# A change to a kernel

A Trainium2 kernel in raw Bass. Each change is traced through the code before it is run; then its result is given, and at the end why.

## The inputs

From the reference program:

~~~python
kernel_name = 'mk_xattn_seq_d2_seqx_r8_60ec42'
~~~

The reference program's inputs, by name, type and shape:

~~~text
x: float32 [8, 256, 256]
ctx_2048: float32 [8, 1601, 256]
mask_BxS2_bf1: bool [8, 1601]
L0_xattn_Wq: float32 [256, 256]
L0_xattn_Wk: float32 [256, 256]
L0_xattn_Wv: float32 [256, 256]
L0_xattn_Wo: float32 [256, 256]
L0_xattn_ln_gamma: float32 [256]
L0_xattn_ln_beta: float32 [256]
L0_xattn_gate: float32 [1]
L1_xattn_ln1_w: float32 [256]
L1_xattn_ln1_b: float32 [256]
L1_xattn_q_w: float32 [256, 256]
L1_xattn_q_b: float32 [256]
L1_xattn_k_w: float32 [256, 256]
L1_xattn_k_b: float32 [256]
L1_xattn_v_w: float32 [256, 256]
L1_xattn_v_b: float32 [256]
L1_xattn_cproj_w: float32 [256, 256]
L1_xattn_cproj_b: float32 [256]
L1_xattn_ln2_w: float32 [256]
L1_xattn_ln2_b: float32 [256]
L1_xattn_fc_w: float32 [256, 1024]
L1_xattn_fc_b: float32 [1024]
L1_xattn_proj_w: float32 [1024, 256]
L1_xattn_proj_b: float32 [256]
~~~

## The kernel

This version passes the check below. Parts that the changes do not touch are left out, as marked.

~~~python
from contextlib import ExitStack
import concourse.bass as bass
from concourse import mybir
F32 = mybir.dt.float32
BF16 = mybir.dt.bfloat16
ALU = mybir.AluOpType
ACT = mybir.ActivationFunctionType
AX = mybir.AxisListType
P = 128
B, T, S, D, H, DH, FF = 8, 256, 1601, 256, 16, 16, 1024
NT = -(-S // P)
LAST = S - (NT - 1) * P
FULL = (NT - 1) * P
CH = D // P
TT = T // P
HG = 4
NG = H // HG
VW = DH + 1
FT = FF // P
PARTS = ((0, 0), (0, 1), (1, 0), (1, 1), (0, 2), (2, 0))
RP = len(PARTS) * DH
RA = RP + 1
RB = RA + 3
CW = 401
CS = 400
LN_EPS = 1e-5
MASKED = -3.0e38
GELU_A, GELU_B = 0.7978845608028654, 0.044715
UNITS = NG * NT
SLOTS = 3
VISITS = NT // 2 + 1
LOOPS = 6
DOUBLES = ({6, 7, 12, 15, 17, 23, 28, 33, 39, 41, 45, 51},
           {5, 7, 12, 14, 19, 23, 25, 30, 37, 40, 44, 49})
EARLY = 6
for doubles in DOUBLES:
    assert all(sum(n - 5 <= u < n + 8 for u in doubles) == 3 for n in (13, 26, 39))
    assert sum(u < 8 for u in doubles) == 2 and sum(u >= 47 for u in doubles) == EARLY - 5
MAXIMA_AT = {9: ("MX", 1), 22: ("MX", 2), 35: ("MX", 3), 48: ("MX", 4)}
PREP0_FIRST_AT = {10: ("T", 0), 11: ("T", 1), 12: ("T", 2), 13: ("T", 3), 14: ("T", 4), 15: ("T", 5), 16: ("T", 6),
                  17: ("K", 0, 0), 18: ("K", 0, 1), 19: ("K", 0, 2), 20: ("K", 0, 3), 21: ("XT",), 23: ("Q",),
                  25: ("K", 1, 0), 28: ("K", 1, 1), 33: ("K", 1, 2), 36: ("K", 1, 3),
                  31: ("V", 0), 38: ("V", 1), 40: ("V", 2), 43: ("V", 3), 45: ("V", 4), 49: ("V", 5), 51: ("V", 6)}
PREP0_AT = {3: ("T", 0), 6: ("T", 1), 8: ("T", 2), 10: ("T", 3), 11: ("T", 4), 12: ("K", 0, 0), 14: ("T", 5),
            15: ("K", 0, 1), 16: ("T", 6), 17: ("K", 0, 2), 18: ("XT",), 20: ("K", 0, 3), 23: ("Q",),
            25: ("K", 1, 0), 27: ("K", 1, 1), 31: ("V", 0), 33: ("K", 1, 2), 36: ("K", 1, 3), 38: ("V", 1),
            40: ("V", 2), 43: ("V", 3), 45: ("V", 4), 49: ("V", 5), 51: ("V", 6)}
PREP1_AT = {1: ("T", 0), 2: ("T", 1), 3: ("T", 2), 4: ("T", 3), 6: ("T", 4), 8: ("T", 5), 11: ("T", 6),
            14: ("K", 0, 0), 16: ("K", 0, 1), 18: ("K", 0, 2), 19: ("XT",), 20: ("K", 0, 3), 23: ("Q",),
            25: ("K", 1, 0), 28: ("K", 1, 1), 30: ("K", 1, 2), 33: ("K", 1, 3), 36: ("V", 0), 38: ("V", 1),
            40: ("V", 2), 43: ("V", 3), 45: ("V", 4), 49: ("V", 5), 51: ("V", 6)}
POST0_AT = {5: ("WO", 0), 7: ("WO", 1)}
POST1_AT = {5: ("WO", 0), 7: ("WO", 1), 10: ("HT",), 12: ("FC", 0), 17: ("FC", 1), 27: ("FC", 2), 32: ("FC", 3),
            37: ("PJ", 0), 41: ("PJ", 1)}
APPLY_AT = {0: 0, 1: 1, 4: 2, 5: 3, 7: 4, 8: 5, 11: 6}
STATS_AT = {31: 0, 32: 1, 34: 2, 36: 3, 38: 4, 40: 5, 44: 6}
CTX_LOAD_AT = (43, 23)
FIRST = ([("XT",)] + [("T", k) for k in range(7)] + [("K", 0, c) for c in range(4)]
         + [("Q",), ("V", 0), ("V", 1), ("V", 2), ("V", 3), ("V", 4), ("K", 1, 0), ("K", 1, 1), ("MX", NG), ("V", 5),
            ("K", 1, 2), ("K", 1, 3), ("V", 6)])
FIRST_CHUNKS = {("MX", NG): range(16), ("V", 5): range(16, 18), ("K", 1, 2): range(18, 20),
                ("K", 1, 3): range(20, 21), ("V", 6): range(21, 16 + EARLY)}
FETCHES = ((slice(0, 8), 2), (slice(8, 12), 3), (slice(12, 16), 4))
class Block:
    def __init__(self, n0, i, prep, prep_b, post, post_b):
        self.n0, self.i, self.par = n0, i, n0 % 2
        self.n = n0 + 2 * i
        self.prep, self.prep_b, self.post, self.post_b = prep, prep_b, post, post_b
        self.attends = 0 <= n0 < 16
        at = {}
        if self.attends:
            at.update({u: m for u, m in MAXIMA_AT.items() if n0 < 15 or m[1] < NG})
        if n0 < 0:
            at.update(enumerate(FIRST))
        for more in ({None: {}, 0: {0: PREP0_FIRST_AT, 2: PREP0_AT}.get(n0, {}), 1: PREP1_AT}[prep],
                     {None: {}, 0: POST0_AT, 1: POST1_AT}[post]):
            assert not set(at) & set(more)
            at.update(more)
        self.pieces = [at[u] for u in sorted(at)]
        self.at = {u: at[u] for u in sorted(at)}
        self.misc0 = 0
    def misc(self, piece):
        return self.misc0 + self.pieces.index(piece)
    def outstanding(self, piece):
        if self.attends:
            return 0
        saver = [{"K": 0, "Q": 0, "WO": 0, "PJ": 0, "MX": 0, "XT": 1, "HT": 1}.get(p[0], 2) for p in self.pieces]
        at = n = self.pieces.index(piece)
        while n and saver[n - 1] == saver[at]:
            n -= 1
        return min(at - n, 2)
    def group(self, g):
        return 4 * self.n + g
    def split(self, o):
        return 9 * (self.n + 1) + o
    def split_ever(self, o):
        return self.n0 >= 0 or o >= 2
    def split_buffer(self, o):
        return (9 * (self.n0 + 1) + o) % 2
    def split_uses(self, o):
        return 9 * self.i + (9 * (self.n0 + 1) + o) // 2
    def uses_through(self, o, buf):
        s = 9 * (self.n0 + 1) + o
        last = s if s % 2 == buf else s - 1
        return 9 * self.i + last // 2 + 1
ORDER = {-1: (0, 0, None, 0), 0: (0, 1, None, 0), 1: (1, 0, 0, 0), 2: (0, 2, 0, 1), 3: (1, 1, 1, 0),
         14: (1, 7, 0, 7), 15: (None, 0, 1, 6), 16: (None, 0, 1, 7)}
def make_block(n0, i):
    prep, pb, post, qb = ORDER[n0]
    at_zero = {n: Block(n, 0, *ORDER[n]) for n in ORDER}
    count = {n: len(b.pieces) for n, b in at_zero.items()}
    blk = Block(n0, i, prep, pb + i, post, qb + i)
    per_loop = count[2] + count[3]
    if n0 <= 3:
        blk.misc0 = sum(count[n] for n in range(-1, n0)) + per_loop * i
    else:
        blk.misc0 = sum(count[n] for n in range(-1, 2)) + per_loop * LOOPS + sum(count[n] for n in range(14, n0))
    return blk
def walk(engine, visit):
    for n0 in (-1, 0, 1):
        visit(make_block(n0, 0))
    with engine.Fori(0, LOOPS) as i:
        for n0 in (2, 3):
            visit(make_block(n0, i))
    for n0 in (14, 15, 16):
        visit(make_block(n0, 0))
def split_no(piece):
    return 4 if piece[0] == "Q" else piece[2] + 5 * piece[1]
def chunk_cols(c):
    return 4 * P if c < 3 else LAST
def unit_chunks(blk, u):
    if blk.n0 < 0:
        return [(NG + c // 16, c % 16) for c in FIRST_CHUNKS.get(blk.at[u], ())]
    if not blk.attends:
        return []
    doubles = DOUBLES[blk.prep == 1]
    first = 16 + EARLY + u + sum(d < u for d in doubles)
    every = range(first, first + 1 + (u in doubles))
    return [(c // 16, c % 16) for c in every if blk.n0 < 15 or c // 16 < NG]
def tile_pair(k):
    return range(2 * k, min(2 * k + 2, NT))
def slot(u):
    return (u + (u >= 2) + (u >= NT + 2)) % SLOTS
def slot_before(u):
    earlier = [v - UNITS for v in range(UNITS)] + list(range(u))
    return next(v for v in reversed(earlier) if slot(v % UNITS) == slot(u))
def ends_visit(u):
    return u % NT % 2 == 0
def visits_through(u):
    return VISITS * (u // NT) + (u % NT + 1) // 2 + 1
def tile_rows(j):
    return P if j < NT - 1 else LAST
def build(nc, x, ctx, mask, Wq0, Wk0, Wv0, Wo0, gamma0, beta0, gate, ln1_w, ln1_b, q_w, q_b, k_w, k_b, v_w, v_b,
          o_w, o_b, ln2_w, ln2_b, fc_w, fc_b, pj_w, pj_b, out):
    scr_k = nc.dram_tensor("scr_k", [CH, 3, P, S], BF16, kind="Internal").ap()
    scr_q = nc.dram_tensor("scr_q", [3, CH, P, T], BF16, kind="Internal").ap()
    scr_max = nc.dram_tensor("scr_max", [2, 3 * HG * TT, P], BF16, kind="Internal").ap()
    scr_mask = nc.dram_tensor("scr_mask", [B, S], BF16, kind="Internal").ap()
    scr_ones = nc.dram_tensor("scr_ones", [P, 3 * 8], BF16, kind="Internal").ap()
    scr_vb = nc.dram_tensor("scr_vb", [D], F32, kind="Internal").ap()
    scr_row = nc.dram_tensor("scr_row", [2, D], F32, kind="Internal").ap()
    es = ExitStack()
    with es:
        def sb(name, shape, dt=F32):
            return es.enter_context(nc.sbuf_tensor(name, shape, dt))
        def sem(name):
            return es.enter_context(nc.semaphore(name))
# ... lines 168 to 184 left out
        ctxn = sb("ctxn", [P, NT, D])
# ... lines 186 to 189 left out
        kst = sb("kst", [RB, H, S], BF16)
        qst = sb("qst", [RB, H, T], BF16)
# ... lines 192 to 218 left out
        p_sc = es.enter_context(nc.psum_tensor("p_sc", [P, 2, 512], F32))
        p_mx = es.enter_context(nc.psum_tensor("p_mx", [P, 2, 2, 512], F32))
        p_acc = es.enter_context(nc.psum_tensor("p_acc", [P, 512], F32))
        p_misc = es.enter_context(nc.psum_tensor("p_misc", [P, 512], F32))
# ... lines 223 to 263 left out
        ctx_in = sem("ctx_in")
# ... lines 265 to 268 left out
        ctx_rstd = sem("ctx_rstd")
        ctx_normed = sem("ctx_normed")
# ... lines 271 to 289 left out
        LOADED, RAW_LOADED = 16 * (7 + 5 + 2 * HG + 3), 16 * 6
        early_ones = max_parts
        def hold(engine, signal, value):
            if not isinstance(value, int):
                value = engine.to_reg(value)
            engine.wait_ge(const_made, 1)
            engine.wait_ge(signal, value)
        def attended_batch(blk):
            return {0: 0, 1: 1, 2: blk.i, 3: blk.i + 2, 14: 6, 15: 7}[blk.n0]
        def next_ctx(blk):
            if blk.n0 == 3:
                j = blk.i + 3
                return (j - j // B).with_bounds(min_val=2, max_val=B - 1)
            return {-1: 1, 0: 0, 1: 2, 2: blk.i + 1}[blk.n0]
        def next_prep_b(blk):
            return blk.i + (2 if blk.n0 == 1 else 3)
        def ctx_load(sp, blk_b, after_misc):
            if after_misc is not None:
                hold(sp, misc_ready, after_misc)
            sp.dma_start(ctxn[:, 0:NT - 1, :], ctx[blk_b, 0:FULL, :].rearrange("(p j) d -> p j d", j=NT - 1)
                         ).then_inc(ctx_in, 16)
            sp.dma_start(ctxn[0:LAST, NT - 1, :], ctx[blk_b, FULL:S, :]).then_inc(ctx_in, 16)
        @block.sync
        def _(sp):
# ... lines 314 to 333 left out
            with nc.allow_non_contiguous_dma(reason="a bias spread over the heads' rows, once"):
                for q in range(HG):
                    sp.dma_start(wo[1][32 * q:32 * q + DH, :, :],
                                  o_w.rearrange("(g q d) e -> q d g e", q=HG, d=DH)[q]).then_inc(loaded, 16)
                    sp.dma_start(vb_pad[1][32 * q:32 * q + DH, :],
                                  v_b.rearrange("(g q d) -> q d g", q=HG, d=DH)[q]).then_inc(loaded, 16)
            sp.dma_start(pj_bias[:, :], pj_b.unsqueeze(0).broadcast_to([P, D])).then_inc(loaded, 16)
            sp.dma_start(tgate, gate.unsqueeze(0).broadcast_to([P, 1])).then_inc(loaded, 16)
# ... lines 342 to 346 left out
            with nc.allow_non_contiguous_dma(reason="a vector from columns, once"):
                sp.dma_start(scr_vb.rearrange("(c p) -> p c", p=P), cols[:, 39:41]).then_inc(vb_moved, 16)
                sp.wait_ge(vb_moved, 16)
                for q in range(HG):
                    sp.dma_start(vb_pad[0][32 * q:32 * q + DH, :],
                                 scr_vb.rearrange("(g q d) -> q d g", q=HG, d=DH)[q]).then_inc(vb_moved, 16)
            sp.wait_ge(mask_stored, 16)
            def place_bias_rows():
                sp.wait_ge(row_saved, 2)
                for l in range(2):
                    sp.dma_start(wo[l][DH:DH + 1, 0, :], bias_row[:, l, :]).then_inc(rows_placed, 16)
            def split_out(blk, piece):
                o = split_no(piece)
                buf = blk.split_buffer(o)
                first = blk.n0 < 0
                hold(sp, low_ready, blk.split(o) + 1)
                if piece[0] == "Q":
                    if not first:
                        for k in range(3):
                            hold(sp, q_in[k], 96 * (blk.n + 1))
                    sp.dma_start(scr_q.rearrange("k m r t -> r k m t"),
                                 parts[buf][:, :, :].rearrange("r k (m t) -> r k m t", m=CH)
                                 ).then_inc(parts_out[buf], 16)
                else:
                    m, c = piece[1:]
                    if not first:
                        for k in ((0,), (1, 2))[m]:
                            hold(sp, k_in[k], 112 * (blk.n + 1))
                    w = chunk_cols(c)
                    sp.dma_start(scr_k[m].rearrange("k r s -> r k s")[:, :, 512 * c:512 * c + w],
                                 parts[buf][:, :, 0:w]).then_inc(parts_out[buf], 16)
            def fetch_keys(n, blk, k, blk_b, first):
                hs, groups = FETCHES[k]
                for buf in range(2):
                    hold(sp, parts_out[buf], 16 * blk.uses_through(3 if k == 0 else 8, buf))
                if not first:
                    hold(sp, scores_ready, 104 * (n - 1) + 26 * groups)
                nh, m = hs.stop - hs.start, hs.start // 8
                rows = slice(DH * hs.start - P * m, DH * hs.stop - P * m)
                for j, (_, kp) in enumerate(PARTS):
                    sp.dma_start(kst[DH * j:DH * j + DH, hs, :], scr_k[m, kp, rows].rearrange("(h d) s -> d h s", d=DH)
                                 ).then_inc(k_in[k], 16)
                sp.dma_start(kst[RP:RP + 1, hs, :], scr_mask[blk_b].unsqueeze(0).unsqueeze(0).broadcast_to([1, nh, S])
                             ).then_inc(k_in[k], 16)
            def fetch_queries(blk, k):
                hs, _ = FETCHES[k]
                for buf in range(2):
                    hold(sp, parts_out[buf], 16 * blk.uses_through(4 if k == 0 else 8, buf))
                m = hs.start // 8
                rows = slice(DH * hs.start - P * m, DH * hs.stop - P * m)
                for j, (qp, _) in enumerate(PARTS):
                    sp.dma_start(qst[DH * j:DH * j + DH, hs, :], scr_q[qp, m, rows].rearrange("(h d) t -> d h t", d=DH)
                                 ).then_inc(q_in[k], 16)
            def maxima_move(blk, g):
                G = blk.group(g)
                slot = g % 2
                hold(sp, misc_saved, blk.misc(("MX", g)) + 1)
                if blk.n0 > 0 or (blk.n0 == 0 and g >= 2):
                    hold(sp, max_in, 16 * (G - 1))
                sp.dma_start(scr_max[slot], max_rows[:, :]).then_inc(max_out, 16)
                hold(sp, max_out, 16 * (G + 1))
                heads = slice(HG * (g % NG), HG * (g % NG) + HG)
                sp.dma_start(qst[RA:RB, heads, :].rearrange("k h t -> k (h t)"),
                             scr_max[slot].rearrange("(k a) t -> k (a t)", k=3)).then_inc(max_in, 16)
            def visit(blk):
                n = blk.n
                if blk.n0 == 0:
                    place_bias_rows()
                if 0 <= blk.n0 < 16:
                    maker = Block(blk.n0 - 1, blk.i, None, 0, None, 0)
                    fetch_keys(n, maker, 2, attended_batch(blk), blk.n0 == 0)
                    fetch_queries(maker, 2)
# ... lines 419 to 421 left out
                for u in units:
                    piece = blk.at.get(u)
                    kind = piece[0] if piece else None
                    if kind in ("K", "Q"):
                        split_out(blk, piece)
                    if piece == ("WO", 1) and blk.post == 0 and blk.prep == 0:
                        hold(sp, misc_saved, blk.misc(piece) + 1)
                        sp.dma_start(xin[1][:, :, :], x[blk.prep_b].rearrange("(p t) d -> p t d", t=TT)
                                     ).then_inc(x_in, 16)
                    if kind == "MX":
                        if blk.post == 1 and piece[1] == NG:
                            hold(sp, y_out, 16 * (blk.post_b + 1))
                        maxima_move(blk, piece[1])
                    if blk.n0 < 14 and (u == CTX_LOAD_AT[blk.par] if blk.attends else piece == ("K", 1, 1)):
                        ctx_load(sp, next_ctx(blk), blk.misc(("T", NT // 2)) + 1)
                    if piece == ("PJ", 1):
                        hold(sp, misc_saved, blk.misc(piece) + 1)
                        sp.dma_start(out[blk.post_b].rearrange("(p t) d -> p t d", t=TT), y[:, :, :]
                                     ).then_inc(y_out, 16)
                    if blk.prep is not None and (u == 26 if blk.attends else piece == ("K", 0, 3)):
                        fetch_keys(n + 1, blk, 0, blk.prep_b, blk.n0 < 0)
                    if blk.prep is not None and (u == 26 if blk.attends else piece == ("Q",)):
                        fetch_queries(blk, 0)
                    if blk.prep is not None and (u == 40 if blk.attends else piece == ("K", 1, 3)):
                        fetch_keys(n + 1, blk, 1, blk.prep_b, blk.n0 < 0)
                        fetch_queries(blk, 1)
            walk(sp, visit)
            sp.wait_ge(y_out, 16 * B)
        def kept_at(blk, prep):
            return xin[0] if blk.n0 == (14 if prep == 1 else 16) else x1_kept
        def gelu_buffers(blk, k):
            if blk.attends:
                return z[:, :, :], z2[:, :, :]
            own = (z[:, :, :], z2[:, :, :], *(rest[:, i, :].rearrange("p (a t) -> p a t", a=2) for i in range(2)))
            return prob[:, k // 2, 2 * (k % 2):2 * (k % 2) + 2, :], own[k]
        def bank(blk, piece):
            at = 0 if blk.attends else blk.pieces.index(piece) % 3
            return p_misc[:, :] if at == 0 else p_sc[:, at - 1, :]
        def gelu_steps(blk, u, after):
            units = list(range(UNITS)) if blk.attends else list(blk.at)
            back = units.index(u) - ((1, 2, 3, 4) if blk.attends else (0, 0, 1, 1))[after]
            piece = blk.at.get(units[back]) if back >= 0 and blk.post == 1 else None
            return [piece[1]] if piece and piece[0] == "FC" else []
        def ctx_apply(engine, blk, js):
            if js[0] == 0:
                hold(engine, ctx_rstd, blk.prep_b + 1)
            for j in js:
                engine.tensor_scalar(ctxn[:, j, :], ctxn[:, j, :], mv[:, j, 0:1], rstd[:, j:j + 1],
                                     ALU.subtract, ALU.mult).then_inc(ctx_normed, 1)
        @block.gpsimd
        def _(pool):
            pool.memset(ctxn[:, NT - 1, :], 0.0).then_inc(const_made, 1)
            pool.memset(early_ones[:, :, :], 1.0).then_inc(const_made, 1)
            pool.memset(ident[:, :], 0.0).then_inc(pool_step, 1)
            pool.memset(ident_h[:, :], 0.0).then_inc(pool_step, 1)
            pool.memset(one_col, 1.0).then_inc(pool_step, 1)
            pool.wait_ge(pool_step, 3)
            for t in (ident, ident_h):
                pool.affine_select(out=t[:, :], in_=t[:, :], compare_op=ALU.not_equal, fill=1.0, base=0,
                                   pattern=[[-1, P]], channel_multiplier=1).then_inc(const_made, 1)
            pool.memset(raw[:, 1536:2560], 0.0).then_inc(const_made, 1)
# ... lines 483 to 488 left out
            for k in range(2):
                pool.memset(vals[k][:, :, :, DH], 1.0).then_inc(const_made, 1)
            pool.wait_ge(pool_step, 4)
            pool.wait_ge(const_made, 12)
            def split_low(blk, piece):
                o = split_no(piece)
                s, buf = blk.split(o), blk.split_buffer(o)
                w = chunk_cols(piece[2]) if piece[0] == "K" else 512
                pool.wait_ge(mid_ready, s + 1)
                pool.tensor_tensor(parts[buf][:, 2, 0:w], rest[:, buf, 0:w], parts[buf][:, 1, 0:w], ALU.subtract
                                   ).then_inc(low_ready, 1)
            def inverse_root(var, dst, b, var_sem, eps_sem, out_sem):
                pool.wait_ge(var_sem, b + 1)
                pool.tensor_tensor(dst, var, ln_eps_col.broadcast_to(list(dst.shape)), ALU.add).then_inc(eps_sem, 1)
                pool.wait_ge(eps_sem, b + 1)
                pool.tensor_tensor(dst, dst, neg_half.broadcast_to(list(dst.shape)), ALU.pow).then_inc(out_sem, 1)
            def cube(blk, k):
                hold(pool, square_ready, 4 * blk.post_b + k + 1)
                pool.tensor_tensor(z2[:, :, :], z2[:, :, :], z[:, :, :], ALU.mult).then_inc(cube_ready, 1)
            def gelu(blk, k):
                hold(pool, tanh_ready, 4 * blk.post_b + k + 1)
                pool.tensor_tensor(g_t[:, 2 * k:2 * k + 2, :], z2[:, :, :], z[:, :, :], ALU.mult).then_inc(gelu_ready, 1)
            def output(G, g):
                pool.wait_ge(den_step, 3 * G + 3)
                pool.tensor_tensor(o_t[:, g, :], o_raw[:, :], o_den[:, :], ALU.mult).then_inc(o_ready, 1)
            def visit(blk):
# ... lines 515 to 517 left out
                for u in units:
                    piece = blk.at.get(u)
                    if blk.prep == 0 and blk.n0 < 2 and u == (7 if blk.attends else -1):
                        inverse_root(mv[:, :, 1], rstd[:, :], blk.prep_b, ctx_var, ctx_eps, ctx_rstd)
                    if blk.n0 in (1, 3) and u == max(STATS_AT) + 2:
                        inverse_root(mv[:, :, 1], rstd[:, :], next_prep_b(blk), ctx_var, ctx_eps, ctx_rstd)
                    if blk.prep == 1 and u == 10:
                        inverse_root(mv2[:, :, 1], rstd2[:, :], blk.prep_b, ln_var[0], ln_eps[0], ln_rstd[0])
                    if blk.prep == 1 and u == 11:
                        pool.tensor_copy(kept_at(blk, blk.prep)[:, :, :], x1[:, :, :]).then_inc(kept, 1)
                    if blk.post == 1 and piece == ("WO", 1):
                        inverse_root(mv2[:, :, 1], rstd2[:, :], blk.post_b, ln_var[1], ln_eps[1], ln_rstd[1])
                        pool.wait_ge(ln_done[1], blk.post_b + 1)
                        pool.tensor_tensor(hid[:, :, :], hid[:, :, :],
                                           pj_bias[:, :].unsqueeze(1).broadcast_to([P, TT, D]), ALU.add
                                           ).then_inc(hid_biased, 1)
                    if blk.n0 == 0 and 8 <= u <= 14:
                        ctx_apply(pool, blk, tile_pair(u - 8))
                    if blk.n0 == 2 and u in APPLY_AT:
                        ctx_apply(pool, blk, tile_pair(APPLY_AT[u]))
                    if blk.attends:
                        for k in gelu_steps(blk, u, 3):
                            gelu(blk, k)
                        for k in gelu_steps(blk, u, 1):
                            cube(blk, k)
                    if blk.attends and u % NT == 2 and (blk.n0 > 0 or u >= NT):
                        output(blk.group(u // NT) - 1, (u // NT - 1) % NG)
                    if piece and piece[0] in ("K", "Q"):
                        split_low(blk, piece)
            walk(pool, visit)
        @block.scalar
        def _(act):
            act.dma_start(mask_u, mask).then_inc(mask_in, 16)
            for k, (dst, src) in enumerate(((wk[0], p_sc[:, 0, :]), (wv[0], p_sc[:, 1, :]), (wq[0], p_mx[:, 0, 0, :]),
                                            (wo[0][:, 0:2, :], p_mx[:, 0, 1, :]), (wo[0][:, 2:4, :], p_mx[:, 1, 0, :]))):
# ... lines 553 to 561 left out
            def save_piece(blk, piece):
# ... lines 563 to 573 left out
                elif kind == "K":
# ... lines 575 to 578 left out
                    act.activation(parts[buf][:, 0, 0:w], res[:, 0:w], ACT.Identity,
                                   bias=kbias[blk.prep][:, piece[1]:piece[1] + 1]).then_inc(high_ready, 1)
                elif kind == "Q":
                    buf = blk.split_buffer(4)
# ... lines 583 to 611 left out
            def square(blk, k):
                zk, tk = gelu_buffers(blk, k)
                act.wait_ge(misc_saved, blk.misc(("FC", k)) + 1)
                if not blk.attends:
                    act.activation(tk, zk, ACT.Square).then_inc(square_ready, 1)
                    return
                act.activation(tk, zk, ACT.Square).then_inc(square_done, 1)
                act.wait_ge(square_done, 4 * blk.post_b + k + 1)
                act.activation(tk, tk, ACT.Identity, bias=one_col, scale=GELU_B).then_inc(square_ready, 1)
            def tanh(blk, k):
                _, tk = gelu_buffers(blk, k)
                act.wait_ge(cube_ready, 4 * blk.post_b + k + 1)
                if not blk.attends:
                    act.activation(tk, tk, ACT.Tanh, scale=GELU_A * GELU_B).then_inc(tanh_ready, 1)
                    return
                act.activation(tk, tk, ACT.Tanh, scale=GELU_A).then_inc(tanh_done, 1)
                act.wait_ge(tanh_done, 4 * blk.post_b + k + 1)
                act.activation(tk, tk, ACT.Identity, bias=one_col).then_inc(tanh_ready, 1)
            def exps(blk, u):
                j, rows = u % NT, tile_rows(u % NT)
                for half in range(2):
                    k = 104 * blk.n + 2 * u + half
                    act.wait_ge(scores_ready, k + 1)
                    if half == 0 and (blk.n0 > 0 or slot_before(u) >= 0):
                        act.wait_ge(weighed, NG * VISITS * blk.n + visits_through(slot_before(u)))
                    act.activation(prob[0:rows, slot(u), 2 * half:2 * half + 2, :].rearrange("p h t -> p (h t)"),
                                   p_sc[0:rows, half, :], ACT.Exp).then_inc(exp_done, 1)
            def save_sums(G, through):
                act.wait_ge(weighed, through)
                if not isinstance(G, int) or G:
                    act.wait_ge(o_ready, G)
                act.activation(o_raw[:, :], p_acc[:, 0:T], ACT.Copy).then_inc(acc_saved, 1)
# ... lines 644 to 671 left out
        def _(dve):
# ... lines 673 to 675 left out
            dve.tensor_copy(raw_o.rearrange("p c g q d -> p (c g q) d")[:, :, 0:DH],
                            raw_wo.rearrange("p c (h d) -> p (c h) d", d=DH)).then_inc(w_padded, 1)
            dve.wait_ge(mask_in, 16)
            for src, dst in ((mask_u[:, 0:FULL].rearrange("b (p j) -> b j p", j=NT - 1),
# ... lines 680 to 684 left out
            def fold_first():
                dve.wait_ge(bias_summed, 1)
                dve.tensor_copy(kbias[0], p_misc[:, 0:2]).then_inc(bias_saved, 1)
                dve.memset(qbias[0], 0.0).then_inc(bias_saved, 1)
                dve.tensor_copy(cols[:, 39:41], p_misc[:, 2:4]).then_inc(bias_saved, 1)
                dve.wait_ge(w_saved, 3)
                for c in range(CH):
                    for w in (wk[0], wv[0]):
                        dve.tensor_scalar(w[:, c, :], w[:, c, :], c_g0[:, c:c + 1], None, ALU.mult
                                          ).then_inc(folded, 1)
                    dve.tensor_scalar(wq[0][:, c, :], wq[0][:, c, :], scale, None, ALU.mult).then_inc(folded, 1)
            def fold_second():
                dve.wait_ge(loaded, LOADED)
# ... lines 698 to 700 left out
                dve.wait_ge(bias_saved, 5)
                dve.tensor_scalar(qbias[1], qbias[1], scale, None, ALU.mult).then_inc(folded, 1)
                for c in range(CH):
                    dve.tensor_scalar(wq[1][:, c, :], wq[1][:, c, :], c_w1[:, c:c + 1], scale, ALU.mult, ALU.mult
# ... lines 705 to 711 left out
            def reduce_chunk(blk, g, c):
                k = 16 * blk.group(g) + c
                dve.wait_ge(chunk_ready, k + 1)
                dve.tensor_reduce(maxes[:, c:c + 1], p_mx[:, c % 2, :, 0:CW], AX.XY, ALU.max).then_inc(chunk_done, 1)
                if c == 15:
                    split_maxima(blk.group(g))
# ... lines 718 to 730 left out
            def divide(G, g, step):
                if step == 0:
                    hold(dve, acc_saved, G + 1)
                    dve.stream_shuffle(o_den[:, :], o_raw[:, :], [DH] * 32).then_inc(den_step, 1)
                    return
                half = slice(P * (step - 1), P * step)
                dve.wait_ge(den_step, 3 * G + 1)
                dve.reciprocal(o_den[:, half], o_den[:, half]).then_inc(den_step, 1)
            def ctx_stat_tiles(blk, js, ahead):
                if js[0] == 0:
                    dve.wait_ge(ctx_in, 32 * (blk.n + 1 + ahead))
                    if blk.n0 < 0:
                        dve.wait_ge(const_made, 1)
                for j in js:
                    ins = dve.bn_stats(st[:, j, :], ctxn[:, j, :])
                if js[-1] == NT - 1:
                    ins.then_inc(ctx_stats, 1)
            def ctx_var_all(b):
                hold(dve, ctx_stats, b + 1)
                for j in range(NT):
                    ins = dve.bn_aggr(mv[:, j, :], st[:, j, :])
                ins.then_inc(ctx_var, 1)
            def ln_rows(k, src, b):
                for t in range(TT):
                    ins = dve.bn_stats(st2[:, t, :], src[:, t, :])
                ins.then_inc(ln_stats[k], 1)
                hold(dve, ln_stats[k], b + 1)
                for t in range(TT):
                    ins = dve.bn_aggr(mv2[:, t, :], st2[:, t, :])
                ins.then_inc(ln_var[k], 1)
            def ln_apply(k, src, b):
                dve.wait_ge(ln_rstd[k], b + 1)
                for t in range(TT):
                    ins = dve.tensor_scalar(normed[:, t, :], src[:, t, :], mv2[:, t, 0:1], rstd2[:, t:t + 1],
                                            ALU.subtract, ALU.mult)
                ins.then_inc(ln_done[k], 1)
            def do_piece(blk, piece):
                kind, m, res = piece[0], blk.misc(piece), bank(blk, piece)
                if kind == "MX":
                    dve.wait_ge(misc_ready, m + 1)
                    if blk.n0 >= 0:
                        dve.wait_ge(max_out, 16 * blk.group(piece[1]))
                    dve.tensor_copy(max_rows[:, :], res[0:24, 0:P // 2].bitcast(BF16)).then_inc(misc_saved, 1)
                elif kind in ("K", "Q"):
                    o = split_no(piece)
                    s, buf = blk.split(o), blk.split_buffer(o)
                    bias = kbias[blk.prep][:, piece[1]:piece[1] + 1] if kind == "K" else None
                    w = chunk_cols(piece[2]) if kind == "K" else 512
                    dve.wait_ge(high_ready, s + 1)
                    if blk.split_ever(o):
                        dve.wait_ge(low_ready, s - 1)
                    if kind == "K":
                        dve.scalar_tensor_tensor(out=rest[:, buf, 0:w], in0=res[:, 0:w], scalar=bias,
                                                 in1=parts[buf][:, 0, 0:w], op0=ALU.add, op1=ALU.subtract
                                                 ).then_inc(misc_saved, 1)
                    else:
                        for c in range(CH):
                            cs = slice(T * c, T * c + T)
                            ins = dve.scalar_tensor_tensor(out=rest[:, buf, cs], in0=res[:, cs],
                                                           scalar=qbias[blk.prep][:, c:c + 1],
                                                           in1=parts[buf][:, 0, cs], op0=ALU.add, op1=ALU.subtract)
                        ins.then_inc(misc_saved, 1)
                    dve.wait_ge(misc_saved, m + 1)
                    dve.tensor_copy(parts[buf][:, 1, 0:w], rest[:, buf, 0:w]).then_inc(mid_ready, 1)
                elif kind == "WO":
                    t, b = piece[1], blk.post_b
                    dve.wait_ge(misc_ready, m + 1)
                    if blk.post == 0:
                        if t == 0 and blk.n0 != 1:
                            dve.wait_ge(kept, b)
                        if blk.n0 == 1:
                            dve.wait_ge(gate_ready, 1)
                        dve.scalar_tensor_tensor(out=x1[:, t, :], in0=res[:, 0:D], scalar=tgate,
                                                 in1=xin[1 - blk.par][:, t, :], op0=ALU.mult, op1=ALU.add
                                                 ).then_inc(misc_saved, 1)
                    else:
                        if t == 0:
                            dve.wait_ge(kept, b + 1)
                        dve.tensor_tensor(hid[:, t, :], res[:, 0:D], kept_at(blk, None)[:, t, :], ALU.add
                                          ).then_inc(misc_saved, 1)
                        if t == 1:
                            dve.wait_ge(misc_saved, m + 1)
                            ln_rows(1, hid, b)
                elif kind == "PJ":
                    t, b = piece[1], blk.post_b
                    dve.wait_ge(misc_ready, m + 1)
                    if t == 0:
                        dve.wait_ge(hid_biased, b + 1)
                        if blk.n0 == 16:
                            dve.wait_ge(y_out, 16 * b)
                    dve.scalar_tensor_tensor(out=y[:, t, :], in0=res[:, 0:D], scalar=0.5, in1=hid[:, t, :],
                                             op0=ALU.mult, op1=ALU.add).then_inc(misc_saved, 1)
            def visit(blk):
                if not blk.attends and blk.prep == 0:
                    ctx_stat_tiles(blk, range(NT), 1)
                    ctx_var_all(blk.prep_b)
                    fold_first()
                    ctx_apply(dve, blk, range(NT))
                if blk.n0 == 16:
                    for step in range(3):
                        divide(blk.group(0) - 1, NG - 1, step)
                for u in (range(UNITS) if blk.attends else list(blk.at)):
                    piece = blk.at.get(u)
                    cs = unit_chunks(blk, u)
                    if blk.attends and piece and piece[0] == "MX":
                        do_piece(blk, piece)
                    for g, c in cs:
                        reduce_chunk(blk, g, c)
                    divides = blk.attends and (blk.n0 > 0 or u >= NT)
                    if divides and u % NT in (1, 2):
                        divide(blk.group(u // NT) - 1, (u // NT - 1) % NG, u % NT)
                    if blk.n0 == 0:
                        if u <= 6:
                            ctx_stat_tiles(blk, tile_pair(u), 1)
                        if u == 6:
                            ctx_var_all(blk.prep_b)
                    if blk.n0 in (1, 3) and u in STATS_AT:
                        ctx_stat_tiles(blk, tile_pair(STATS_AT[u]), 2)
                    if blk.n0 in (1, 3) and u == max(STATS_AT) + 1:
                        ctx_var_all(next_prep_b(blk))
                    if blk.post == 1 and (u == 8 if blk.attends else piece == ("HT",)):
                        ln_apply(1, hid, blk.post_b)
                    if blk.prep == 1 and u == 10:
                        if blk.post == 1:
                            dve.wait_ge(ln_done[1], blk.post_b + 1)
                        else:
                            dve.wait_ge(misc_saved, blk.misc(("WO", 1)) + 1)
                        ln_rows(0, x1, blk.prep_b)
                    if blk.prep == 1 and u == 13:
                        if blk.post == 1:
                            dve.wait_ge(misc_saved, blk.misc(("HT",)) + 1)
                        ln_apply(0, x1, blk.prep_b)
                    if not blk.attends:
                        for k in gelu_steps(blk, u, 1):
# ... lines 865 to 881 left out
        def _(pe):
# ... lines 883 to 900 left out
            def shifts(into, jobs):
                for w, shift, col, nm in jobs:
                    for m in range(nm):
                        for c in range(CH):
                            ins = mm(into[:, col + m:col + m + 1], w[:, c, P * m:P * m + P], shift[:, c:c + 1],
                                     start=(c == 0), stop=(c == CH - 1))
                ins.then_inc(bias_summed, 1)
# ... lines 908 to 911 left out
            def second_setup():
# ... lines 913 to 920 left out
                ins.then_inc(row_summed, 1)
            def scores(blk, u, half):
                g, j = u // NT, u % NT
                rows = tile_rows(j)
                k = 104 * blk.n + 2 * u + half
                if blk.n0 > 0 or u:
                    pe.wait_ge(exp_done, k - 1)
                elif half == 0:
                    pe.wait_ge(misc_saved, blk.misc0)
                    pe.wait_ge(const_made, 12)
                if half == 0 and j == 0:
                    pe.wait_ge(max_in, 16 * (blk.group(g) + 1))
                for q in range(2):
                    h = HG * g + 2 * half + q
                    ins = mm(p_sc[0:rows, half, T * q:T * q + T], kst[0:RB, h, P * j:P * j + rows],
                             qst[0:RB, h, :], start=True, stop=True)
                ins.then_inc(scores_ready, 1)
            def chunk(blk, g, c):
                k = 16 * blk.group(g) + c
                if blk.n0 >= 0 or g > NG or c >= 2:
                    pe.wait_ge(chunk_done, k - 1)
                elif c == 0:
                    pe.wait_ge(ones_in, 32)
                    pe.wait_ge(row_saved, 2)
                    pe.wait_ge(folded, 3 * CH + 1 + 2 * CH)
                at, gg = (blk.n + 1, g - NG) if g >= NG else (blk.n, g)
                if c == 0 and gg != 1:
                    pe.wait_ge(k_in[max(gg - 1, 0)], 112 * (at + 1))
                    pe.wait_ge(q_in[max(gg - 1, 0)], 96 * (at + 1))
                h, t, half = HG * gg + c // 4, c // 2 % 2, c % 2
                for w in range(2):
                    s0 = 2 * CS * half + CS * w
                    ins = mm(p_mx[:, c % 2, w, 0:CW], qst[0:RA, h, P * t:P * t + P], kst[0:RA, h, s0:s0 + CW],
                             start=True, stop=True)
                ins.then_inc(chunk_ready, 1)
            def weigh(par, units_before, G, u, first):
                g = u // NT
                pe.wait_ge(exp_done, 2 * units_before + 2)
                if u % NT == 0 and not first:
                    pe.wait_ge(acc_saved, G)
                for v in (u - 1, u) if u % NT else (u,):
                    j = v % NT
                    rows = tile_rows(j)
                    for q in range(HG):
                        h = HG * g + q
                        ins = mm(p_acc[32 * q:32 * q + VW, 0:T],
                                 vals[par][0:rows, j, h, :], prob[0:rows, slot(v), q, :],
                                 start=(j == 0), stop=(j == NT - 1))
                ins.then_inc(weighed, 1)
            def do_piece(blk, piece):
                kind, m, res = piece[0], blk.misc(piece), bank(blk, piece)
                before = m - blk.outstanding(piece)
                if blk.n0 >= 0 or before:
                    pe.wait_ge(misc_saved, before)
                if kind == "T":
                    k = piece[1]
                    js = range(2 * k, min(2 * k + 2, NT))
                    if blk.prep == 0:
                        pe.wait_ge(ctx_normed, NT * blk.prep_b + js[-1] + 1)
                    elif k == 0:
                        pe.wait_ge(ctx_in, 32 * (blk.n + 2))
# ... lines 982 to 1001 left out
                elif kind in ("XT", "HT"):
# ... lines 1003 to 1005 left out
                    elif blk.prep == 1:
                        pe.wait_ge(ln_done[0], blk.prep_b + 1)
                        src = normed
                    else:
                        pe.wait_ge(x_in, 16 * (blk.prep_b + 1))
                        src = xin[1 - blk.par]
                    for c in range(CH):
# ... lines 1013 to 1015 left out
                elif kind == "Q":
                    for mo in range(CH):
                        for c in range(CH):
                            ins = mm(res[:, T * mo:T * mo + T], wq[blk.prep][:, c, P * mo:P * mo + P],
                                     y[:, c, :], start=(c == 0), stop=(c == CH - 1))
                elif kind == "WO":
                    t = piece[1]
                    pe.wait_ge(o_ready, blk.group(0))
                    pe.wait_ge(rows_placed, 32)
                    for g in range(NG):
                        ins = mm(res[:, 0:D], o_t[:, g, P * t:P * t + P], wo[blk.post][:, g, :],
                                 start=(g == 0), stop=(g == NG - 1))
                elif kind == "FC":
                    for a in range(2):
                        f = 2 * piece[1] + a
                        for c in range(CH):
                            ins = mm(res[:, T * a:T * a + T], wfc[:, c, P * f:P * f + P], x_t[:, c, :],
                                     start=(c == 0), stop=(c == CH - 1))
                elif kind == "PJ":
                    t = piece[1]
                    pe.wait_ge(gelu_ready, 4 * (blk.post_b + 1))
                    for f in range(FT):
                        ins = mm(res[:, 0:D], g_t[:, f, P * t:P * t + P], wpj[:, f, :],
                                 start=(f == 0), stop=(f == FT - 1))
                elif kind == "MX":
                    pe.wait_ge(max_split, blk.group(piece[1]) + 1)
                    ins = nc.tensor.transpose(res[0:24, 0:P // 2].bitcast(BF16),
                                              max_parts[:, :, :].rearrange("p k a -> p (k a)"), ident_h[:, :])
                ins.then_inc(misc_ready, 1)
            def weigh_last_of_before(blk):
                weigh(1 - blk.par, UNITS * blk.n - 1, 0, UNITS - 1, False)
            def visit(blk):
                for u in (range(UNITS) if blk.attends else list(blk.at)):
                    piece = blk.at.get(u)
                    cs = unit_chunks(blk, u)
                    if blk.attends:
                        scores(blk, u, 0)
                        if piece and piece[0] == "MX":
                            do_piece(blk, piece)
                        if cs:
                            chunk(blk, *cs[0])
                        scores(blk, u, 1)
                        if len(cs) > 1:
                            chunk(blk, *cs[1])
                        if piece and piece[0] != "MX":
                            do_piece(blk, piece)
                        if u == 0:
                            if blk.n0 > 0:
                                weigh_last_of_before(blk)
                        elif ends_visit(u - 1):
                            weigh(blk.par, UNITS * blk.n + u - 1, blk.group((u - 1) // NT), u - 1,
                                  blk.n0 == 0 and u == 1)
                    elif blk.n0 == 16 and u == list(blk.at)[0]:
                        weigh_last_of_before(blk)
                    if not blk.attends:
                        for g, c in cs:
                            chunk(blk, g, c)
                        do_piece(blk, piece)
                        if blk.n0 < 0 and piece == ("Q",):
                            second_setup()
            walk(pe, visit)
_INS = ['x', 'ctx_2048', 'mask_BxS2_bf1', 'L0_xattn_Wq', 'L0_xattn_Wk', 'L0_xattn_Wv', 'L0_xattn_Wo',
        'L0_xattn_ln_gamma', 'L0_xattn_ln_beta', 'L0_xattn_gate', 'L1_xattn_ln1_w', 'L1_xattn_ln1_b', 'L1_xattn_q_w',
        'L1_xattn_q_b', 'L1_xattn_k_w', 'L1_xattn_k_b', 'L1_xattn_v_w', 'L1_xattn_v_b', 'L1_xattn_cproj_w',
        'L1_xattn_cproj_b', 'L1_xattn_ln2_w', 'L1_xattn_ln2_b', 'L1_xattn_fc_w', 'L1_xattn_fc_b', 'L1_xattn_proj_w',
        'L1_xattn_proj_b']
def kernel(**inputs):
    import numpy as _np
# ... lines 1084 to 1088 left out
    for name in _INS:
# ... lines 1090 to 1093 left out
        args.append(nc.dram_tensor(f"in_{name}_dram", a.shape, _mybir.dt.from_np(a.dtype), kind="ExternalInput").ap())
    args.append(nc.dram_tensor("out_0_dram", (B, T, D), F32, kind="ExternalOutput").ap())
# ... lines 1096 to 1099 left out
~~~

## The check

Each version is built for the chip and then run in the instruction-level simulator with its race detector on. The run must end, and the outputs must be finite and agree with the reference within bounds. A version can fail by a data race, a semaphore race, a deadlock, NaN or inf, wrong values, a read of memory that it has not written, or a refusal by the build. The simulator fills memory that was never written with NaN and refuses most reads of bytes that still belong to an earlier tile.

## Change 1, to the kernel above

~~~diff
--- before.py
+++ after.py
@@ -30,29 +30,27 @@
 SLOTS = 3
 VISITS = NT // 2 + 1
 LOOPS = 6
-DOUBLES = ({6, 7, 12, 15, 17, 23, 28, 33, 39, 41, 45, 51},
-           {5, 7, 12, 14, 19, 23, 25, 30, 37, 40, 44, 49})
+CHUNKS_AT = (1, 1, 2, 0, 2, 1, 2, 0, 2, 0, 2, 1, 2)
 EARLY = 6
-for doubles in DOUBLES:
-    assert all(sum(n - 5 <= u < n + 8 for u in doubles) == 3 for n in (13, 26, 39))
-    assert sum(u < 8 for u in doubles) == 2 and sum(u >= 47 for u in doubles) == EARLY - 5
+assert sum(CHUNKS_AT) == 16 and EARLY + sum(CHUNKS_AT[:9]) >= 16
 MAXIMA_AT = {9: ("MX", 1), 22: ("MX", 2), 35: ("MX", 3), 48: ("MX", 4)}
 PREP0_FIRST_AT = {10: ("T", 0), 11: ("T", 1), 12: ("T", 2), 13: ("T", 3), 14: ("T", 4), 15: ("T", 5), 16: ("T", 6),
                   17: ("K", 0, 0), 18: ("K", 0, 1), 19: ("K", 0, 2), 20: ("K", 0, 3), 21: ("XT",), 23: ("Q",),
                   25: ("K", 1, 0), 28: ("K", 1, 1), 33: ("K", 1, 2), 36: ("K", 1, 3),
                   31: ("V", 0), 38: ("V", 1), 40: ("V", 2), 43: ("V", 3), 45: ("V", 4), 49: ("V", 5), 51: ("V", 6)}
-PREP0_AT = {3: ("T", 0), 6: ("T", 1), 8: ("T", 2), 10: ("T", 3), 11: ("T", 4), 12: ("K", 0, 0), 14: ("T", 5),
-            15: ("K", 0, 1), 16: ("T", 6), 17: ("K", 0, 2), 18: ("XT",), 20: ("K", 0, 3), 23: ("Q",),
-            25: ("K", 1, 0), 27: ("K", 1, 1), 31: ("V", 0), 33: ("K", 1, 2), 36: ("K", 1, 3), 38: ("V", 1),
-            40: ("V", 2), 43: ("V", 3), 45: ("V", 4), 49: ("V", 5), 51: ("V", 6)}
-PREP1_AT = {1: ("T", 0), 2: ("T", 1), 3: ("T", 2), 4: ("T", 3), 6: ("T", 4), 8: ("T", 5), 11: ("T", 6),
-            14: ("K", 0, 0), 16: ("K", 0, 1), 18: ("K", 0, 2), 19: ("XT",), 20: ("K", 0, 3), 23: ("Q",),
-            25: ("K", 1, 0), 28: ("K", 1, 1), 30: ("K", 1, 2), 33: ("K", 1, 3), 36: ("V", 0), 38: ("V", 1),
-            40: ("V", 2), 43: ("V", 3), 45: ("V", 4), 49: ("V", 5), 51: ("V", 6)}
+PREP0_AT = {1: ("T", 0), 2: ("T", 1), 4: ("T", 2), 6: ("T", 3), 8: ("T", 4), 10: ("T", 5), 12: ("T", 6),
+            13: ("K", 0, 0), 14: ("K", 0, 1), 15: ("K", 0, 2), 17: ("XT",), 19: ("K", 0, 3), 21: ("Q",),
+            23: ("K", 1, 0), 25: ("K", 1, 1), 28: ("K", 1, 2), 30: ("K", 1, 3), 32: ("V", 0), 34: ("V", 1),
+            36: ("V", 2), 38: ("V", 3), 41: ("V", 4), 43: ("V", 5), 47: ("V", 6)}
+PREP1_AT = {1: ("T", 0), 2: ("T", 1), 4: ("T", 2), 6: ("T", 3), 8: ("T", 4), 10: ("T", 5), 12: ("T", 6),
+            13: ("K", 0, 0), 15: ("K", 0, 1), 17: ("K", 0, 2), 19: ("XT",), 21: ("K", 0, 3), 23: ("Q",),
+            25: ("K", 1, 0), 28: ("K", 1, 1), 30: ("K", 1, 2), 32: ("K", 1, 3), 34: ("V", 0), 36: ("V", 1),
+            38: ("V", 2), 41: ("V", 3), 43: ("V", 4), 45: ("V", 5), 47: ("V", 6)}
 POST0_AT = {5: ("WO", 0), 7: ("WO", 1)}
-POST1_AT = {5: ("WO", 0), 7: ("WO", 1), 10: ("HT",), 12: ("FC", 0), 17: ("FC", 1), 27: ("FC", 2), 32: ("FC", 3),
-            37: ("PJ", 0), 41: ("PJ", 1)}
-APPLY_AT = {0: 0, 1: 1, 4: 2, 5: 3, 7: 4, 8: 5, 11: 6}
+POST1_AT = {5: ("WO", 0), 7: ("WO", 1), 11: ("HT",), 14: ("FC", 0), 20: ("FC", 1), 27: ("FC", 2), 33: ("FC", 3),
+            40: ("PJ", 0), 42: ("PJ", 1)}
+APPLY_AHEAD_AT = {47: 0, 49: 1, 51: 2}
+APPLY_AT = {0: 3, 1: 4, 3: 5, 5: 6}
 STATS_AT = {31: 0, 32: 1, 34: 2, 36: 3, 38: 4, 40: 5, 44: 6}
 CTX_LOAD_AT = (43, 23)
 FIRST = ([("XT",)] + [("T", k) for k in range(7)] + [("K", 0, c) for c in range(4)]
@@ -133,9 +131,8 @@
         return [(NG + c // 16, c % 16) for c in FIRST_CHUNKS.get(blk.at[u], ())]
     if not blk.attends:
         return []
-    doubles = DOUBLES[blk.prep == 1]
-    first = 16 + EARLY + u + sum(d < u for d in doubles)
-    every = range(first, first + 1 + (u in doubles))
+    first = 16 + EARLY + 16 * (u // NT) + sum(CHUNKS_AT[:u % NT])
+    every = range(first, first + CHUNKS_AT[u % NT])
     return [(c // 16, c % 16) for c in every if blk.n0 < 15 or c // 16 < NG]
 def tile_pair(k):
     return range(2 * k, min(2 * k + 2, NT))
@@ -148,6 +145,8 @@
     return u % NT % 2 == 0
 def visits_through(u):
     return VISITS * (u // NT) + (u % NT + 1) // 2 + 1
+def product_rows(j):
+    return slice(j, RP, len(PARTS))
 def tile_rows(j):
     return P if j < NT - 1 else LAST
 def build(nc, x, ctx, mask, Wq0, Wk0, Wv0, Wo0, gamma0, beta0, gate, ln1_w, ln1_b, q_w, q_b, k_w, k_b, v_w, v_b,
@@ -384,7 +383,7 @@
                 nh, m = hs.stop - hs.start, hs.start // 8
                 rows = slice(DH * hs.start - P * m, DH * hs.stop - P * m)
                 for j, (_, kp) in enumerate(PARTS):
-                    sp.dma_start(kst[DH * j:DH * j + DH, hs, :], scr_k[m, kp, rows].rearrange("(h d) s -> d h s", d=DH)
+                    sp.dma_start(kst[product_rows(j), hs, :], scr_k[m, kp, rows].rearrange("(h d) s -> d h s", d=DH)
                                  ).then_inc(k_in[k], 16)
                 sp.dma_start(kst[RP:RP + 1, hs, :], scr_mask[blk_b].unsqueeze(0).unsqueeze(0).broadcast_to([1, nh, S])
                              ).then_inc(k_in[k], 16)
@@ -395,7 +394,7 @@
                 m = hs.start // 8
                 rows = slice(DH * hs.start - P * m, DH * hs.stop - P * m)
                 for j, (qp, _) in enumerate(PARTS):
-                    sp.dma_start(qst[DH * j:DH * j + DH, hs, :], scr_q[qp, m, rows].rearrange("(h d) t -> d h t", d=DH)
+                    sp.dma_start(qst[product_rows(j), hs, :], scr_q[qp, m, rows].rearrange("(h d) t -> d h t", d=DH)
                                  ).then_inc(q_in[k], 16)
             def maxima_move(blk, g):
                 G = blk.group(g)
@@ -462,9 +461,9 @@
             back = units.index(u) - ((1, 2, 3, 4) if blk.attends else (0, 0, 1, 1))[after]
             piece = blk.at.get(units[back]) if back >= 0 and blk.post == 1 else None
             return [piece[1]] if piece and piece[0] == "FC" else []
-        def ctx_apply(engine, blk, js):
+        def ctx_apply(engine, b, js):
             if js[0] == 0:
-                hold(engine, ctx_rstd, blk.prep_b + 1)
+                hold(engine, ctx_rstd, b + 1)
             for j in js:
                 engine.tensor_scalar(ctxn[:, j, :], ctxn[:, j, :], mv[:, j, 0:1], rstd[:, j:j + 1],
                                      ALU.subtract, ALU.mult).then_inc(ctx_normed, 1)
@@ -532,9 +531,11 @@
                                            pj_bias[:, :].unsqueeze(1).broadcast_to([P, TT, D]), ALU.add
                                            ).then_inc(hid_biased, 1)
                     if blk.n0 == 0 and 8 <= u <= 14:
-                        ctx_apply(pool, blk, tile_pair(u - 8))
+                        ctx_apply(pool, blk.prep_b, tile_pair(u - 8))
                     if blk.n0 == 2 and u in APPLY_AT:
-                        ctx_apply(pool, blk, tile_pair(APPLY_AT[u]))
+                        ctx_apply(pool, blk.prep_b, tile_pair(APPLY_AT[u]))
+                    if blk.n0 in (1, 3) and u in APPLY_AHEAD_AT:
+                        ctx_apply(pool, next_prep_b(blk), tile_pair(APPLY_AHEAD_AT[u]))
                     if blk.attends:
                         for k in gelu_steps(blk, u, 3):
                             gelu(blk, k)
@@ -825,7 +826,7 @@
                     ctx_stat_tiles(blk, range(NT), 1)
                     ctx_var_all(blk.prep_b)
                     fold_first()
-                    ctx_apply(dve, blk, range(NT))
+                    ctx_apply(dve, blk.prep_b, range(NT))
                 if blk.n0 == 16:
                     for step in range(3):
                         divide(blk.group(0) - 1, NG - 1, step)
@@ -1050,21 +1051,23 @@
                     cs = unit_chunks(blk, u)
                     if blk.attends:
                         scores(blk, u, 0)
+                        scores(blk, u, 1)
                         if piece and piece[0] == "MX":
                             do_piece(blk, piece)
-                        if cs:
-                            chunk(blk, *cs[0])
-                        scores(blk, u, 1)
-                        if len(cs) > 1:
-                            chunk(blk, *cs[1])
-                        if piece and piece[0] != "MX":
-                            do_piece(blk, piece)
+                        if u % NT == 1:
+                            chunk(blk, *cs.pop(0)) if cs else None
                         if u == 0:
                             if blk.n0 > 0:
                                 weigh_last_of_before(blk)
                         elif ends_visit(u - 1):
                             weigh(blk.par, UNITS * blk.n + u - 1, blk.group((u - 1) // NT), u - 1,
                                   blk.n0 == 0 and u == 1)
+                        if cs:
+                            chunk(blk, *cs[0])
+                        if piece and piece[0] != "MX":
+                            do_piece(blk, piece)
+                        if len(cs) > 1:
+                            chunk(blk, *cs[1])
                     elif blk.n0 == 16 and u == list(blk.at)[0]:
                         weigh_last_of_before(blk)
                     if not blk.attends:
~~~

### Trace

1. Hunks, in order.
 - `DOUBLES` becomes `CHUNKS_AT`: which units issue the maxima chunks (`p_mx`, `chunk_ready`, `chunk_done`).
 - `PREP0_AT`, `PREP1_AT`, `POST1_AT` move pieces to other units (`p_misc`, `misc_ready`, `misc_saved`).
 - `APPLY_AHEAD_AT` is new and `APPLY_AT` shrinks: when `ctxn` is normalised (`ctx_normed`, `ctx_rstd`).
 - `unit_chunks` uses the new table.
 - `product_rows` is new: rows of `kst` and `qst` filled by DMA (`k_in`, `q_in`).
 - `ctx_apply` takes `b` in place of `blk`; its DVE and pool callers follow, and a pool call is added for `n0 in (1, 3)`.
 - The PE `visit` reorders scores, chunks, weigh and pieces.

2. Chunk table. The sum 1+1+2+0+2+1+2+0+2+0+2+1+2 is 16, and the first nine give 11, so 6+11 = 17 >= 16 holds. In group block 0 the first chunk is 22. Prefixes after units 0..8 are 1, 2, 4, 4, 6, 7, 9, 9, 11, so chunk 31 (prefix index 9) falls in unit 8. ("MX", 1) is at unit 9, so `max_split` can be met. Across blocks, 22..85 is followed by 86 = 64+22. Chunk 64, the first of the next block, falls at unit 34 (54+10). It waits on `k_in[0]` and `q_in[0]`, fetched at u == 26 after Q at 21 or 23. The counts agree.

3. Rows. `slice(j, 96, 6)` gives rows j, j+6, ..., j+90, which is 16 rows. For j = 0..5 the slices cover 0..95 once each. `kst` and `qst` use the same mapping, so the contraction pairs part j, depth d with itself. Mask row 96 and the rows from `RA` are untouched. Dim 0 alone steps partitions, which is the form the Trainium skill requires of an SBUF-side DMA. The innermost run stays a contiguous row of S or T. Matmul reads remain `0:RB` and `0:RA`. This closes.

4. PE order. Could both scores ahead of the weigh starve the exps? `scores(u, 1)` waits for `exp_done` >= k-1, that is, exp(u-1, 1). In the old code `scores(u, 1)` also preceded that unit's weigh, so no weigh moved behind it. At u % 13 == 1 there is one chunk; `cs.pop(0)` empties the list before the weigh, and `cs` is a list. DVE reduces all of a unit's chunks before its K or Q piece, while PE now issues the piece before the second chunk. That piece waits only on the previous piece's `misc_saved`, and the second chunk waits on `chunk_done` two chunks back. Neither points forward. The weigh at u = 14 now precedes that unit's piece and waits for `acc_saved` G; the ACT `visit` that places `save_sums` is left out, so its place relative to `save_piece` cannot be settled.

5. `ctxn` in an ordinary trip. Block 3, i = 0 (n = 3) loads at u = 23 after T6 (unit 12). Statistics run at 31..44, the variance at 45, and `inverse_root` at 46. The new calls at 47, 49, 51 apply pairs 0, 1, 2, that is tiles 0..5, with b = 3. Then block 2, i = 1 (prep 0, b = 3) applies pairs 3..6 at units 0, 1, 3, 5. Its T0 at unit 1 waits for `ctx_normed` >= 13*3+2. Batches 0, 1, 2 contributed 39, so tiles 0 and 1 satisfy it. Block 1 does the same for b = 2. The raw reload at u = 43 of block 2 comes after T6, which waited for all 13. This trip closes.

6. `ctxn` in the last trip: which block follows block 3 at i = 5? `LOOPS` is 6, so that block is n = 13, and block 14 follows with `14: (1, 7, 0, 7)`, so its prep is 1, not 0. `next_ctx` for block 13 gives j = 8 and 8 - 8//8 = 7, so batch 7 is loaded at u = 23. Block 14 reads it through `elif k == 0: pe.wait_ge(ctx_in, 32 * (blk.n + 2))`. This is the layer-1 context, consumed raw: block 2 loads the context of block 3 at u = 43, and nothing normalises it before block 3's T pieces.

7. Does the added call run at i = 5? Its test is `blk.n0 in (1, 3) and u in APPLY_AHEAD_AT`, with no test of i, and the loop body is shared by all six trips. `next_prep_b` gives b = 8, and `hold(engine, ctx_rstd, 9)` is met, because the statistics and `inverse_root` at u = 46 also run in that trip. In the old code those surplus statistics only wrote `mv` and `rstd`, so they were harmless. Now the pool rewrites `ctxn` tiles 0..5 in place, subtracting the mean and multiplying by the inverse root.

8. Does anything order those writes against block 14's reads? T0, T1, T2 on PE are at units 1, 2, 4 and read tiles 0..5. The prep 1 branch has no `ctx_normed` wait in the printed lines; the remainder of T (982 to 1001) is left out. Other pool signals after unit 47 of block 13:
 - `o_ready` is next raised by `output` at unit 2 of block 14. PE waits for it at ("WO", 0), unit 5, after T2.
 - `low_ready` was last raised in block 13 at unit 32, by ("K", 1, 3).
 - `gelu_ready` for FC 3 came at unit 37, before the applies.
 - `save_sums(G)` on ACT for block 13's last group waits for `o_ready` >= G, which was raised at unit 41.
 No printed chain carries the writes at 47..51 to PE before T0. The engines have independent streams ordered only by semaphores, as the Trainium skill states, so a later unit number is no order.

9. Consequence for the result. Even if the pool finishes first, block 14 computes layer-1 K and V for batch 7 from six normalised tiles and seven raw ones, so batch 7 would be wrong. The reads and writes touch the same SBUF bytes with no wait between them, so the race detector meets the fault before any output comparison.

10. Remaining places. The `APPLY_AT` counts in block 2 are complete: pairs 0..2 ahead, 3..6 in the block. POST1 pieces share no unit with PREP1 or MX: 11, 14, 20, 27, 33, 40, 42 are free of them. `PREP0_AT` is free of units 5, 7, 9, 22, 35, 48. The assertion on `at` passes.

11. Weighing. The unguarded apply-ahead in trip i = 5 is certain to execute. It writes `ctxn` tiles 0..5 with no ordering against block 14's T0..T2. The forecast is a data race on `ctxn` between the pool and PE; wrong values for batch 7 are the second manifestation. The ACT placement in step 4 remains a lesser, unproven risk.

Verdict before the run: it fails with a data race (chance of passing: 5 in 100).

### Result

The version failed with a data race.

~~~text
RaceCondition: Single-core race (core 0)
READ(ctxn) without proper synchronization with prior op WRITE(ctxn) which is Pool instruction #408, but this READ is only synchronized with Pool instructions through #405.
Prior Instruction I-1637 :  PL TensorScalarPtr wait:S[ctx_rstd]>=R[Pool_tmp_1629] out=[dt.float32@ctxn_set:[[3328, 128], [1, 256]]] in=[dt.float32@ctxn_set:[[3328, 128], [1, 256]], dt.float32@mv_set:[[26, 128], [1, 1]], dt.float32@rstd_set:[[13, 128], [1, 1]]] op0=AluOpType.subtract reverse0=False op1=AluOpType.mult reverse1=False apply_transpose=False is_tensor_scalar_addr=False is_scalar_tensor_tensor=False is_tensor_tensor_scan=False negate_second_output=False  update:S[ctx_normed]++1
Current Instruction I-12011 :  PE Matmult wait:S[ctx_in]>=512 out=[dt.float32@p_misc_set:[[512, 128], [1, 128]]] in=[dt.float32@ident_set:[[128, 128], [1, 128]], dt.float32@ctxn_set:[[3328, 128], [1, 128]]] start_tensor_calc=True stop_tensor_calc=True is_transpose=True tile_size=(128, 128) tile_position=(0, 0) 
~~~

## Trying a fix

Steps 6 to 8 found this fault. PE `Matmult` I-12011 is block 14's first transpose: its wait, `ctx_in` >= 512, is 32 * (14 + 2). The message says that it is synchronized with Pool only through #405, while apply-ahead write #408 (I-1637) to `ctxn` lies beyond. Batch 7 must be raw again.

~~~diff
--- before.py
+++ after.py
@@ -412,4 +412,10 @@
                 if blk.n0 == 0:
                     place_bias_rows()
+                if blk.n0 == 14:
+                    ahead = 2 * len(APPLY_AHEAD_AT)
+                    sp.wait_ge(ctx_normed, NT * B + ahead)
+                    sp.dma_start(ctxn[:, 0:ahead, :],
+                                 ctx[B - 1, 0:FULL, :].rearrange("(p j) d -> p j d", j=NT - 1)[:, 0:ahead, :]
+                                 ).then_inc(ctx_in, 16)
                 if 0 <= blk.n0 < 16:
                     maker = Block(blk.n0 - 1, blk.i, None, 0, None, 0)
@@ -980,5 +986,5 @@
                         pe.wait_ge(ctx_normed, NT * blk.prep_b + js[-1] + 1)
                     elif k == 0:
-                        pe.wait_ge(ctx_in, 32 * (blk.n + 2))
+                        pe.wait_ge(ctx_in, 32 * (blk.n + 2) + 16 if blk.n0 == 14 else 32 * (blk.n + 2))
                     for j in js:
                         r = tile_rows(j)
~~~

Eight batches give 104 increments of `ctx_normed`, and the surplus trip gives 6, so 110 orders the reload after every pool write. PE then waits for 528, which includes the reload, and reads raw tiles 0 to 5; tiles 6 to 12 were never normalised. DVE's earlier wait for 512 precedes the new increments. Nothing waits backwards. The remaining risks are the left-out ACT order against the moved weigh, and a left-out use of `ctx_in`. Chance of passing: 80 in 100.

The patched version passed the check.

The pass confirms that `ctx_normed` >= 110, the reload and PE's wait for 528 close the race, and that the left-out ACT order allows the moved weigh; the patched version was not run on a chip. It cures the fault. The surplus normalisation in the last trip still runs, and its six tiles are loaded twice. SP's later fetches and block 14's first transpose now wait behind that work.

## Why change 1 failed

The deciding rule is the Trainium skill's: engines run in parallel and only semaphores order them. In the kernel before the change, normalisation ran only in blocks whose own T pieces wait on `ctx_normed`, so a context wanted raw was never touched. On a chip, layer 1 could read tiles of batch 7 half rewritten or already normalised (not run).

The trace in hindsight. Steps 6 to 8 decided it: last trip, unguarded branch, no chain to PE.

Step 7 is false in "only wrote `mv` and `rstd`": the surplus `bn_stats` also write `st`. The conclusion stands, since `ctxn` was only read.

Step 8 rested partly on the unseen remainder of T, and the race report settles that. Step 4 left the ACT `visit` open. The patched version keeps the new PE order, chunk table and `product_rows`, so its pass shows that the check found no fault in what steps 2 to 4 examined. Step 9's wrong values for batch 7 were never seen in a run, since the race stopped the failing version first.

To carry over. When in-place work is moved ahead into a preceding loop block, trace the last trip into the block after the loop, and check that its readers are ordered after the new writer, by a wait of their own or through a chain of waits, and want the changed data.
